# Query bias moved from a TensorE preparation job to VectorE multiply-and-reduce, with the preparation jobs renumbered

A Trainium2 kernel in raw Bass, reviewed for correctness before it was run.

## The reference

~~~python
import numpy as np
import jax
import jax.numpy as jnp
def _softmax(x, axis=-1):
    return jax.nn.softmax(x, axis=axis)
def _gelu(x):
    return jax.nn.gelu(x, approximate=True)
def _silu(x):
    return jax.nn.silu(x)
def _sigmoid(x):
    return jax.nn.sigmoid(x)
def _layernorm(x, axis=-1, eps=1e-05):
    m = jnp.mean(x, axis=axis, keepdims=True)
    v = jnp.var(x, axis=axis, keepdims=True)
    return (x - m) / jnp.sqrt(v + eps)
def _scatter_add(tgt, idx, src, axis=0):
    return tgt.at[idx].add(src)
def _segment_sum(src, seg, n):
    return jax.ops.segment_sum(src, seg, n)
kernel_name = 'mk_xattn_seq_d2_seqx_r2_52002c'
def setup_inputs(seed: int=0):
    np.random.seed(seed)
    _w = jnp.asarray
    def _rec_inputs():
        import jax
        import jax.numpy as jnp
        _rk = jax.random.key(seed)
        x = -0.0005207 + 1.001 * jax.random.normal(jax.random.fold_in(_rk, 1), (2, 2048, 512), jnp.float32)
        _lenS = 2048 - jax.random.randint(jax.random.fold_in(_rk, 7), (2,), 0, max(1, 2048 // 4) + 1, jnp.int32)
        _lenS2 = 77 - jax.random.randint(jax.random.fold_in(_rk, 8), (2,), 0, max(1, 77 // 4) + 1, jnp.int32)
        _ctx_1024P = jax.random.normal(jax.random.fold_in(_rk, 11), (2, 16, 512), jnp.float32)
        _ctx_1024c = jax.random.dirichlet(jax.random.fold_in(_rk, 511), 0.3 * jnp.ones((16,), jnp.float32), (2, 77))
        _ctx_1024t = jnp.einsum('bsk,bkd->bsd', _ctx_1024c, _ctx_1024P)
        _ctx_1024t = _ctx_1024t * jax.lax.rsqrt(jnp.mean(jnp.square(_ctx_1024t)) + 1e-12) * 0.953939
        ctx_1024 = 4.13588e-05 + 0.999923 * (_ctx_1024t + 0.3 * jax.random.normal(jax.random.fold_in(_rk, 611), (2, 77, 512), jnp.float32))
        itok_S_0_4092 = jax.random.randint(jax.random.fold_in(_rk, 12), (2048,), 0, 4093, jnp.int32)
        return (x, ctx_1024, itok_S_0_4092)
    x, ctx_1024, itok_S_0_4092 = _rec_inputs()
    def _L0_xattn_setup():
        import jax, jax.numpy as jnp
        import numpy as np
        B, Q, K, D, H = (2, 512, 2048, 512, 16)
        DH = D // H
        LN_EPS = 1e-05
        def char_aware_mask(wb, cb, q_len, k_len):
            ws, we = (wb[:-1], wb[1:])
            nW = ws.shape[0]
            cs = cb[ws]
            ce = cb[we - 1]
            q = jnp.arange(q_len)
            i = jnp.clip(jnp.searchsorted(wb, q, side='right') - 1, 0, nW - 1)
            valid = (q >= ws[i]) & (q < we[i])
            j = jnp.arange(k_len)[None, :]
            in_char = (j >= cs[i][:, None]) & (j < ce[i][:, None])
            ps = ws[jnp.maximum(i - 1, 0)]
            in_prev = (i > 0)[:, None] & (j >= ps[:, None]) & (j < ws[i][:, None])
            ns = we[i]
            ne = wb[jnp.minimum(i + 2, nW)]
            in_next = (i < nW - 1)[:, None] & (j >= ns[:, None]) & (j < ne[:, None])
            return (valid[:, None] & (in_char | in_prev | in_next)).astype(jnp.float32)
        key = jax.random.key(seed)
        ks = jax.random.split(key, 10)
        queries = jax.random.normal(ks[0], (B, Q, D), jnp.float32)
        keys = jax.random.normal(ks[1], (B, K, D), jnp.float32)
        values = jax.random.normal(ks[2], (B, K, D), jnp.float32)
        word_boundaries = jnp.arange(0, Q + 1, 8, dtype=jnp.int32)
        char_boundaries = jnp.sort(jax.random.randint(ks[3], (Q,), 0, K + 1, dtype=jnp.int32))
        s = 0.02
        ln_gamma = jnp.ones((D,), jnp.float32)
        ln_beta = jnp.zeros((D,), jnp.float32)
        in_proj_w = jax.random.normal(ks[4], (3 * D, D), jnp.float32) * s
        in_proj_b = jnp.zeros((3 * D,), jnp.float32)
        out_w = jax.random.normal(ks[5], (D, D), jnp.float32) * s
        out_b = jnp.zeros((D,), jnp.float32)
        return dict(queries=queries, keys=keys, values=values, word_boundaries=word_boundaries, char_boundaries=char_boundaries, ln_gamma=ln_gamma, ln_beta=ln_beta, in_proj_w=in_proj_w, in_proj_b=in_proj_b, out_w=out_w, out_b=out_b)
    _L0_xattn_all = _L0_xattn_setup()
    _L0_xattn_in = {k: v for k, v in _L0_xattn_all.items() if k in ('word_boundaries', 'ln_gamma', 'ln_beta', 'in_proj_w', 'in_proj_b', 'out_w', 'out_b')}
    del _L0_xattn_all
    def _L1_xattn_setup():
        import jax, jax.numpy as jnp
        import numpy as np
        MODEL_DIM = 512
        NUM_HEADS = 8
        B, L = (16, 1024)
        key = jax.random.key(seed)
        ks = jax.random.split(key, 12)
        s = 1.0 / np.sqrt(MODEL_DIM)
        d = MODEL_DIM
        return {'query': jax.random.normal(ks[0], (B, L, d), jnp.float32), 'key_': jax.random.normal(ks[1], (B, L, d), jnp.float32), 'value': jax.random.normal(ks[2], (B, L, d), jnp.float32), 'Wq': jax.random.uniform(ks[3], (d, d), jnp.float32, -s, s), 'bq': jax.random.uniform(ks[4], (d,), jnp.float32, -s, s), 'Wk': jax.random.uniform(ks[5], (d, d), jnp.float32, -s, s), 'bk': jax.random.uniform(ks[6], (d,), jnp.float32, -s, s), 'Wv': jax.random.uniform(ks[7], (d, d), jnp.float32, -s, s), 'bv': jax.random.uniform(ks[8], (d,), jnp.float32, -s, s), 'Wo': jax.random.uniform(ks[9], (d, d), jnp.float32, -s, s), 'bo': jax.random.uniform(ks[10], (d,), jnp.float32, -s, s)}
    _L1_xattn_all = _L1_xattn_setup()
    _L1_xattn_in = {k: v for k, v in _L1_xattn_all.items() if k in ('Wq', 'bq', 'Wk', 'bk', 'Wv', 'bv', 'Wo', 'bo')}
    del _L1_xattn_all
    return {'x': x, 'ctx_1024': ctx_1024, 'itok_S_0_4092': itok_S_0_4092, 'L0_xattn_word_boundaries': _L0_xattn_in['word_boundaries'], 'L0_xattn_ln_gamma': _L0_xattn_in['ln_gamma'], 'L0_xattn_ln_beta': _L0_xattn_in['ln_beta'], 'L0_xattn_in_proj_w': _L0_xattn_in['in_proj_w'], 'L0_xattn_in_proj_b': _L0_xattn_in['in_proj_b'], 'L0_xattn_out_w': _L0_xattn_in['out_w'], 'L0_xattn_out_b': _L0_xattn_in['out_b'], 'L1_xattn_Wq': _L1_xattn_in['Wq'], 'L1_xattn_bq': _L1_xattn_in['bq'], 'L1_xattn_Wk': _L1_xattn_in['Wk'], 'L1_xattn_bk': _L1_xattn_in['bk'], 'L1_xattn_Wv': _L1_xattn_in['Wv'], 'L1_xattn_bv': _L1_xattn_in['bv'], 'L1_xattn_Wo': _L1_xattn_in['Wo'], 'L1_xattn_bo': _L1_xattn_in['bo']}
def reference(x, ctx_1024, itok_S_0_4092, L0_xattn_word_boundaries, L0_xattn_ln_gamma, L0_xattn_ln_beta, L0_xattn_in_proj_w, L0_xattn_in_proj_b, L0_xattn_out_w, L0_xattn_out_b, L1_xattn_Wq, L1_xattn_bq, L1_xattn_Wk, L1_xattn_bk, L1_xattn_Wv, L1_xattn_bv, L1_xattn_Wo, L1_xattn_bo):
    import jax
    import jax.numpy as jnp
    def _L0_xattn_ref(queries, keys, values, word_boundaries, char_boundaries, ln_gamma, ln_beta, in_proj_w, in_proj_b, out_w, out_b):
        import jax, jax.numpy as jnp
        import numpy as np
        B, Q, K, D, H = (2, 512, 2048, 512, 16)
        DH = D // H
        LN_EPS = 1e-05
        def char_aware_mask(wb, cb, q_len, k_len):
            ws, we = (wb[:-1], wb[1:])
            nW = ws.shape[0]
            cs = cb[ws]
            ce = cb[we - 1]
            q = jnp.arange(q_len)
            i = jnp.clip(jnp.searchsorted(wb, q, side='right') - 1, 0, nW - 1)
            valid = (q >= ws[i]) & (q < we[i])
            j = jnp.arange(k_len)[None, :]
            in_char = (j >= cs[i][:, None]) & (j < ce[i][:, None])
            ps = ws[jnp.maximum(i - 1, 0)]
            in_prev = (i > 0)[:, None] & (j >= ps[:, None]) & (j < ws[i][:, None])
            ns = we[i]
            ne = wb[jnp.minimum(i + 2, nW)]
            in_next = (i < nW - 1)[:, None] & (j >= ns[:, None]) & (j < ne[:, None])
            return (valid[:, None] & (in_char | in_prev | in_next)).astype(jnp.float32)
        b, q_len, d = queries.shape
        k_len = keys.shape[1]
        mask = char_aware_mask(word_boundaries, char_boundaries, q_len, k_len)
        mu = jnp.mean(queries, axis=-1, keepdims=True)
        var = jnp.var(queries, axis=-1, keepdims=True)
        x = (queries - mu) * jax.lax.rsqrt(var + LN_EPS) * ln_gamma + ln_beta
        wq, wk, wv = jnp.split(in_proj_w, 3, axis=0)
        bq, bk, bv = jnp.split(in_proj_b, 3)
        qh = (x @ wq.T + bq).reshape(b, q_len, H, DH)
        kh = (keys @ wk.T + bk).reshape(b, k_len, H, DH)
        vh = (values @ wv.T + bv).reshape(b, k_len, H, DH)
        scale = 1.0 / jnp.sqrt(jnp.asarray(DH, queries.dtype))
        scores = jnp.einsum('bqhd,bkhd->bhqk', qh * scale, kh) + mask[None, None]
        attn = jax.nn.softmax(scores, axis=-1)
        ctx = jnp.einsum('bhqk,bkhd->bqhd', attn, vh).reshape(b, q_len, d)
        out = ctx @ out_w.T + out_b
        return queries + out
    def _L1_xattn_ref(query, key_, value, Wq, bq, Wk, bk, Wv, bv, Wo, bo):
        import jax, jax.numpy as jnp
        import numpy as np
        MODEL_DIM = 512
        NUM_HEADS = 8
        B, L = (16, 1024)
        residual = query
        q = jnp.einsum('bld,de->ble', query, Wq) + bq
        k = jnp.einsum('bld,de->ble', key_, Wk) + bk
        v = jnp.einsum('bld,de->ble', value, Wv) + bv
        scale = (MODEL_DIM // NUM_HEADS) ** (-0.5)
        attn = jnp.einsum('bqd,bkd->bqk', q, k) * scale
        attn = jax.nn.softmax(attn, axis=-1)
        ctx = jnp.einsum('bqk,bkd->bqd', attn, v)
        out = jnp.einsum('bld,de->ble', ctx, Wo) + bo
        return residual + out
    x = _L0_xattn_ref(x, ctx_1024, ctx_1024, L0_xattn_word_boundaries, itok_S_0_4092, L0_xattn_ln_gamma, L0_xattn_ln_beta, L0_xattn_in_proj_w, L0_xattn_in_proj_b, L0_xattn_out_w, L0_xattn_out_b)
    x = _L1_xattn_ref(x, ctx_1024, ctx_1024, L1_xattn_Wq, L1_xattn_bq, L1_xattn_Wk, L1_xattn_bk, L1_xattn_Wv, L1_xattn_bv, L1_xattn_Wo, L1_xattn_bo)
    return x
_drawn_inputs = setup_inputs
def setup_inputs(seed=0):
    import zlib
    import numpy as np
    out = dict(_drawn_inputs(seed))
    spreads = {'L0_xattn_ln_gamma': (1.0, 0.6),
     'L0_xattn_ln_beta': (0.0, 0.8),
     'L0_xattn_in_proj_b': (0.0, 0.1),
     'L0_xattn_out_b': (0.0, 0.1)}
    factors = {'L1_xattn_bq': 8.0, 'L1_xattn_bk': 8.0, 'L1_xattn_bv': 4.008}
    for name, (base, spread) in spreads.items():
        noise = np.random.default_rng([zlib.crc32(name.encode()), seed]).standard_normal(out[name].shape)
        drawn = base * np.exp(spread * noise) if base else spread * noise
        out[name] = jnp.asarray(drawn.astype(out[name].dtype))
    for name, factor in factors.items():
        out[name] = (out[name] * factor).astype(out[name].dtype)
    return out
~~~

## The kernel before

This version passed the check below.

Parts that the change does not touch are left out, as marked.

~~~python
from contextlib import ExitStack
import concourse.bass as bass
from concourse import mybir
ALU = mybir.AluOpType
ACT = mybir.ActivationFunctionType
AX = mybir.AxisListType
F32 = mybir.dt.float32
F32R = mybir.dt.float32r
F16 = mybir.dt.float16
BF16 = mybir.dt.bfloat16
I32 = mybir.dt.int32
P = 128
EPS = 1e-5
def two_cross_attentions(
    nc: bass.Bass,
    x: bass.AP,
    ctx_in: bass.AP,
    char_bounds: bass.AP,
    word_bounds: bass.AP,
    gamma: bass.AP,
    beta: bass.AP,
    w_in: bass.AP,
# ... lines 23 to 34 left out
):
    B, S, D = x.shape
    J = ctx_in.shape[1]
    H = 16
    DH = D // H
    KT = D // P
    HPT = P // DH
    W = word_bounds.shape[0] - 1
    T = 512
    SUB = T // P
    QT = S // T
    NT = B * QT
    NCB = char_bounds.shape[0]
    CC = NCB // P
    SCALE0 = float(DH) ** -0.5
    SCALE1 = float(D // 8) ** -0.5
    GJ = HPT * J
    BJ = B * J
    NV = 9
    AHEAD = 2
    NPROB = HPT + AHEAD
# ... lines 56 to 58 left out
    with ExitStack() as ctx:
        def sem(name):
            return ctx.enter_context(nc.semaphore(name))
        def keep(name, shape, dt):
            return ctx.enter_context(nc.sbuf_tensor(name, shape, dt))
# ... lines 64 to 87 left out
        banks = ctx.enter_context(nc.psum_tensor("banks", [P, 8, 512], F32))
# ... lines 89 to 98 left out
        with ExitStack() as prep:
            def tmp(name, shape, dt):
                return prep.enter_context(nc.sbuf_tensor(name, shape, dt))
# ... lines 102 to 119 left out
            with ExitStack() as early:
                pick = early.enter_context(nc.sbuf_tensor("pick", [P, CC, 2 * W], BF16))
# ... lines 122 to 124 left out
            gs = tmp("gs", [P, KT], F32)
            cb_i = tmp("cb_i", [CC, P], I32)
            cb_f = tmp("cb_f", [CC, P], F32)
            cb_c = tmp("cb_c", [P, CC], BF16)
            wb_i = tmp("wb_i", [P, W + 1], I32)
            wb32 = tmp("wb32", [P, W + 1], F32)
            widx = tmp("widx", [P, 2 * W], F32)
            widx2 = tmp("widx2", [P, 2 * W], F32)
            kcol = tmp("kcol", [P, CC], F32)
            wcol_i = tmp("wcol_i", [W, 4], I32)
            wcol = tmp("wcol", [W, 4], F32)
            ce_cs = tmp("ce_cs", [P, 1], F32)
            ce_cs2 = tmp("ce_cs2", [P, 1], F32)
            p1ones = tmp("p1ones", [P, 2], F32)
            dve_mark = tmp("dve_mark", [P, 1], F32)
            cend = tmp("cend", [W, 1], F32)
            ge = tmp("ge", [W, 3, J], F32)
            rng = tmp("rng", [W, 3, J], F32)
            wT0 = tmp("wT0", [P, KT, D], F32)
            ctxT0 = tmp("ctxT0", [P, KT, BJ], F32)
            v0T = tmp("v0T", [P, KT, BJ], F32)
        with ExitStack() as last_only:
            rd_last = last_only.enter_context(nc.sbuf_tensor("rd_last", [P, 2, T], F32))
        zT_hi = keep("zT_hi", [P, KT, T], F32R)
        zT_lo = keep("zT_lo", [P, KT, T], F32R)
# ... lines 150 to 153 left out
        with ExitStack() as heads_only:
            prob = heads_only.enter_context(nc.sbuf_tensor("prob", [J, NPROB, T], F32))
        assert NPROB == 6
        begun = keep("begun", [W, T], F32)
        rd = keep("rd", [P, T], F32)
# ... lines 159 to 164 left out
        with ExitStack() as z_only:
            z = z_only.enter_context(nc.sbuf_tensor("z", [P, SUB, D], F32))
# ... lines 167 to 179 left out
        s_ctx = sem("s_ctx")
        s_wq = sem("s_wq")
        s_wk = sem("s_wk")
        s_wv = sem("s_wv")
        s_w1 = [sem(f"s_w1_{i}") for i in range(5)]
        s_bias1 = sem("s_bias1")
        s_kstack = sem("s_kstack")
        const_ready = sem("const_ready")
        job_done = sem("job_done")
        act_took = sem("act_took")
        dve_took = sem("dve_took")
        pool_step = sem("pool_step")
        cb_ready = sem("cb_ready")
        gs_ready = sem("gs_ready")
        hi_done = sem("hi_done")
        wo_split = sem("wo_split")
        prep_lo = sem("prep_lo")
        wq_split = sem("wq_split")
        k_split = sem("k_split")
        kdiag_done = sem("kdiag_done")
        v0T_done = sem("v0T_done")
        v0T_ready = sem("v0T_ready")
        v0_done = sem("v0_done")
        v0_ready = sem("v0_ready")
        prep_step = sem("prep_step")
        bq1_ready = sem("bq1_ready")
        pick_ready = sem("pick_ready")
        act_prepared = sem("act_prepared")
        dve_prepared = sem("dve_prepared")
        x_loaded = [[sem(f"x_loaded{i}_{sub}") for sub in range(SUB)] for i in range(2)]
# ... lines 210 to 246 left out
        p1Tlo_ready = sem("p1Tlo_ready")
        out_done = sem("out_done")
        out_ready = sem("out_ready")
        def at(t, per, c):
            return t * per + c
        JCTX = 0
        JWK = JCTX + 2
        JV = JWK + KT
        JK = JV + 1
        JWQ = JK + KT
        JWQ1 = JWQ + KT
        JK1 = JWQ1 + KT
        JQB = JK1 + KT
        JM = JQB + 1
        JP = JM + KT
        JV1 = JP + 1
        JWO = JV1 + KT
        JVWT = JWO + KT
        JVW = JVWT + KT
        JW2 = JVW + B
        JCOL = JW2 + KT
        JC = JCOL + 1
        JWV = JC + 1
        NJ = JWV + KT
        assert JV % 2 == 0 and JQB % 2 == 1 and JP % 2 == 0
        ACT_JOBS = (NJ + 1) // 2
        NCONST = 8 + KT + 2 * B
        SCORE_BANKS = [(0, 1, 7)[h % 3] for h in range(H - HPT)] + [0, 1] * (HPT // 2)
        TURN_BANKS = (7, 7, 0, 1)
        MAX_BANKS = (2, 7, 0, 1)
        V_BQ, V_BK, V_GAMMA, V_BETA, V_BOUT, V_BQ1, V_BK1, V_BV1, V_BV = range(NV)
        def taken(eng, n):
            if n % 2 == 0:
                eng.wait_ge(act_took, n // 2 + 1)
            else:
                eng.wait_ge(dve_took, n // 2 + 1)
        def vcol(v, k):
            return vcols[:, v * KT + k:v * KT + k + 1]
        block = ctx.enter_context(nc.Block())
        @block.sync
        def _(sp):
            w_in_v = w_in.rearrange("(t p) d -> p t d", p=P)
            def rows(dst, src, signal):
                sp.dma_start(dst[:, :, :], src.rearrange("(t p) d -> p t d", p=P)).then_inc(signal, 16)
            sp.dma_start(ctx_sb[:, :, :], ctx_in.rearrange("b j d -> j b d")).then_inc(s_ctx, 16)
            sp.dma_start(w_in_sb[:, KT:2 * KT, :], w_in_v[:, KT:2 * KT, :]).then_inc(s_wk, 16)
            vecs = [b_in[0:D], b_in[D:2 * D], gamma, beta, b_out, bq1, bk1, bv1, b_in[2 * D:3 * D]]
            for n, v in enumerate(vecs):
                sp.dma_start(vrows[n * KT:(n + 1) * KT, :], v.rearrange("(k p) -> k p", p=P)).then_inc(s_vec, 16)
            sp.dma_start(cb_i[:, :], char_bounds.rearrange("(c p) -> c p", p=P)).then_inc(s_vec, 16)
            sp.dma_start(w_in_sb[:, 0:KT, :], w_in_v[:, 0:KT, :]).then_inc(s_wq, 16)
            rows(wq1_sb, wq1, s_w1[0])
            wb = word_bounds.rearrange("(w o) -> w o", o=1)
            with nc.allow_non_contiguous_dma(reason="65 word boundaries, one per partition"):
                for dst, src in (((0, W, 0), (0, W)), ((0, W, 1), (1, W + 1)),
                                 ((0, 1, 2), (0, 1)), ((1, W, 2), (0, W - 1)),
                                 ((0, W - 1, 3), (2, W + 1)), ((W - 1, W, 3), (W, W + 1))):
                    sp.dma_start(wcol_i[dst[0]:dst[1], dst[2]:dst[2] + 1], wb[src[0]:src[1], :]).then_inc(s_word, 16)
            sp.dma_start(wb_i[:, :], word_bounds.rearrange("(o w) -> o w", o=1).broadcast_to([P, W + 1])).then_inc(s_word, 16)
            for sub in range(SUB):
                sp.dma_start(xs[0][:, sub, :], x_t[0, 0, :, sub]).then_inc(x_loaded[0][sub], 16)
            sp.wait_ge(job_done, JWK + KT)
            rows(wk1_sb, wk1, s_w1[1])
            rows(wv1_sb, wv1, s_w1[2])
            rows(w_out_sb, w_out, s_w1[3])
            sp.wait_ge(job_done, JWQ + KT)
            rows(wo1_sb, wo1, s_w1[4])
            sp.dma_start(w_in_sb[:, 2 * KT:3 * KT, :], w_in_v[:, 2 * KT:3 * KT, :]).then_inc(s_wv, 16)
            sp.wait_ge(k_split, 1)
            for slot, src in enumerate((kT_hi, kT_hi, kT_lo)):
                for a in range(HPT):
                    for b in range(B):
                        sp.dma_start(kstack[DH * slot:DH * (slot + 1), b, a::HPT, :].bitcast(F32),
                                     src[DH * a:DH * (a + 1), :, b, :].bitcast(F32)).then_inc(s_kstack, 16)
            sp.wait_ge(job_done, JM + KT)
            for b in range(B):
                sp.dma_start(vw1[J:J + 1, b, :], bo1.rearrange("(o d) -> o d", o=1)).then_inc(s_bias1, 16)
                sp.dma_start(vw1[J + 1:J + 2, b, :], b_out.rearrange("(o d) -> o d", o=1)).then_inc(s_bias1, 16)
            for sub in range(SUB):
                sp.dma_start(xs[1][:, sub, :], x_t[1, 0, :, sub]).then_inc(x_loaded[1][sub], 16)
            def load(t_prev, q, s):
                for sub in range(SUB):
                    sp.wait_ge(x_stored[sub], at(t_prev, 16, 16))
                    sp.dma_start(xs[s][:, sub, :], x_t[s, q, :, sub]).then_inc(x_loaded[s][sub], 16)
            def stack(t, halves=1):
                ks = KT // halves
                for k0 in range(0, KT, ks):
                    sp.wait_ge(qlo_ready, at(t, KT, k0 + ks))
                    sp.wait_ge(qhi_ready, at(t, KT, k0 + ks))
                    for slot, src in enumerate((q_hi, q_lo, q_hi)):
                        for a in range(HPT):
                            sp.dma_start(qstack[DH * slot:DH * (slot + 1), a + k0 * HPT:(k0 + ks) * HPT:HPT, :].bitcast(F32),
                                         src[DH * a:DH * (a + 1), k0:k0 + ks, :].bitcast(F32))\
                              .then_inc(stack_loaded, 16)
            def spread_max(t):
                sp.wait_ge(mrows_ready, at(t, 1, 1))
                for i in range(2):
                    sp.dma_start(qstack[96:P, i * H // 2:(i + 1) * H // 2, :].bitcast(F32),
                                 mrows[:, :].unsqueeze(1).broadcast_to([2 * H, H // 2, T])).then_inc(mrows_spread[i], 16)
            def store(t, q, s):
                for sub in range(SUB):
                    sp.wait_ge(out_ready, at(t, SUB, SUB + sub + 1))
                    sp.dma_start(out_t[s, q, :, sub], xs[s][:, sub, :]).then_inc(x_stored[sub], 16)
            stack(0, halves=2)
            spread_max(0)
# ... lines 352 to 363 left out
            for sub in range(SUB):
                sp.wait_ge(x_stored[sub], 16 * NT)
        @block.gpsimd
        def _(pool):
            n = 0
            def link(ins):
                nonlocal n
                n += 1
# ... lines 372 to 417 left out
        def _(pe):
            def job(n):
                if n >= 8:
                    taken(pe, n - 8)
                return bank[n % 8]
            def turn_weight(n0, src, row0, k):
                b = job(n0 + k)
                for e in range(KT):
                    last = pe.transpose(b[:, e * P:(e + 1) * P], src[:, row0 + e, k * P:(k + 1) * P], ident[:, :])
                last.then_inc(job_done, 1)
            def product(n, terms, shape):
                b = job(n)
                for i, (l, r) in enumerate(terms):
                    last = pe.matmul(b[0:shape[0], 0:shape[1]], l, r, start=i == 0, stop=i == len(terms) - 1)
                last.then_inc(job_done, 1)
            def mf(k):
                return m_f[:, k, :, :].rearrange("p b j -> p (b j)")
            pe.wait_ge(const_ready, 1)
            pe.wait_ge(s_ctx, 16)
            for n in range(2):
                b = job(JCTX + n)
                for kk in range(2):
                    for bb in range(B):
                        k = 2 * n + kk
                        last = pe.transpose(b[:, kk * BJ + bb * J:kk * BJ + (bb + 1) * J],
                                            ctx_sb[:, bb, k * P:(k + 1) * P], ident[0:J, 0:J])
                last.then_inc(job_done, 1)
            pe.wait_ge(s_wk, 16)
            for k in range(KT):
                turn_weight(JWK, w_in_sb, KT, k)
            pe.wait_ge(s_vec, 16 * (NV + 1))
            b = job(JV)
            pe.wait_ge(cb_ready, 1)
            pe.transpose(b[:, 0:NV * KT], vrows[:, :], ident[0:NV * KT, 0:NV * KT])
            pe.transpose(b[:, NV * KT:NV * KT + CC], cb_f[:, :], ident[0:CC, 0:CC]).then_inc(job_done, 1)
            for n in (JWK + 3, JWK + 2, JCTX, JCTX + 1):
                taken(pe, n)
            for m in range(KT):
                product(JK + m, [(wT1[:, k, m * P:(m + 1) * P], ctxT0[:, k, :]) for k in range(KT)], (P, BJ))
            pe.wait_ge(s_wq, 16)
            for k in range(KT):
                turn_weight(JWQ, w_in_sb, 0, k)
            pe.wait_ge(s_w1[0], 16)
            for k in range(KT):
                turn_weight(JWQ1, wq1_sb, 0, k)
            pe.wait_ge(s_w1[1], 16)
            for m in range(KT):
                product(JK1 + m, [(wk1_sb[:, k, m * P:(m + 1) * P], ctxT0[:, k, :]) for k in range(KT)], (P, BJ))
            taken(pe, JWQ + 3)
            taken(pe, JWQ + 2)
            taken(pe, JV)
            b = job(JQB)
            for m in range(KT):
                for k in range(KT):
                    last = pe.matmul(b[:, m:m + 1], wT0[:, k, m * P:(m + 1) * P], vcol(V_BETA, k),
                                     start=k == 0, stop=k == KT - 1)
            last.then_inc(job_done, 1)
            taken(pe, JK1 + 3)
            taken(pe, JK1 + 2)
            for m in range(KT):
                product(JM + m, [(wT1[:, k, m * P:(m + 1) * P], k1T[:, k, :]) for k in range(KT)], (P, BJ))
            pe.wait_ge(pick_ready, CC)
            b = job(JP)
            for c in range(CC):
                last = pe.matmul(b[:, 0:1], pick[:, c, :], cb_c[:, c:c + 1], start=c == 0, stop=c == CC - 1)
            last.then_inc(job_done, 1)
            pe.wait_ge(s_w1[2], 16)
            for m in range(KT):
                product(JV1 + m, [(wv1_sb[:, k, m * P:(m + 1) * P], ctxT0[:, k, :]) for k in range(KT)], (P, BJ))
            pe.wait_ge(s_w1[3], 16)
            for k in range(KT):
                turn_weight(JWO, w_out_sb, 0, k)
            taken(pe, JV1 + 3)
            taken(pe, JV1 + 2)
            pe.wait_ge(s_w1[4], 16)
            for m in range(KT):
                product(JVWT + m, [(wo1_sb[:, k, m * P:(m + 1) * P], v1T[:, k, :]) for k in range(KT)], (P, BJ))
            for m in range(KT):
                taken(pe, JVWT + m)
            for bb in range(B):
                b = job(JVW + bb)
                for k in range(KT):
                    last = pe.transpose(b[0:J, k * P:(k + 1) * P], vwT[:, k, bb * J:(bb + 1) * J], ident[:, :])
                last.then_inc(job_done, 1)
            taken(pe, JM + 3)
            taken(pe, JM + 2)
            for m in range(KT):
# ... lines 505 to 509 left out
            for bb in range(B):
                for k in range(KT):
                    pe.matmul(b[0:J, bb:bb + 1], m_f[:, k, bb, :], vcol(V_BOUT, k), start=k == 0, stop=False)
                for k in range(KT):
                    last = pe.matmul(b[0:J, bb:bb + 1], k1T[:, k, bb * J:(bb + 1) * J], bq1_cols[:, k:k + 1],
                                     start=False, stop=k == KT - 1)
            last.then_inc(job_done, 1)
            pe.wait_ge(s_wv, 16)
            for k in range(KT):
# ... lines 519 to 628 left out
            def out_part(t, sub, ks):
                for k in ks:
                    for l, r in ((0, 0), (0, 1), (1, 0)):
                        pe.matmul(bank[3 + sub][:, :], aT[l][:, k, sub * P:(sub + 1) * P], wo[r][:, k, :],
                                  start=k == 0 and l + r == 0, stop=False)
            def out_proj(t, sub):
                out_part(t, sub, range(KT))
# ... lines 636 to 640 left out
            def second_out(t, s, sub):
# ... lines 642 to 646 left out
                pe.matmul(bank[3 + sub][:, :], p1T_lo[:, part], vw1_hi[:, s, :],
                          start=False, stop=True).then_inc(out_done, 1)
            def v0_transposed(m):
                for k in range(KT):
                    last = pe.matmul(bank[3 + m][:, 0:BJ], wT0[:, k, m * P:(m + 1) * P], ctxT0[:, k, :],
                                     start=k == 0, stop=k == KT - 1)
                last.then_inc(v0T_done, 1)
            taken(pe, NJ - 1 - (NJ - 1 - 7) % 8)
            turn_z(0, 0, att[:, 0])
            for n in range(NJ - 8, NJ):
                taken(pe, n)
            v0_transposed(0)
            turn_z(0, 1, att[:, 1])
            v0_transposed(1)
            turn_z(0, 2, att[:, 0])
            turn_z(0, 3, att[:, 1])
            pe.wait_ge(act_prepared, 1)
            pe.wait_ge(dve_prepared, 1)
            project_q(0, 0)
            max_scores(0, 0)
            v0_transposed(2)
            turn_max(0)
            v0_transposed(3)
            pe.wait_ge(v0T_ready, KT)
            for bb in range(B):
                for k in range(KT):
                    last = pe.transpose(bank[3 + bb][0:J, k * P:(k + 1) * P], v0T[:, k, bb * J:(bb + 1) * J],
                                        ident[:, :])
                last.then_inc(v0_done, 1)
# ... lines 676 to 678 left out
            def tile(t, q, s, more=True):
# ... lines 680 to 682 left out
                for g in range(KT):
                    for h in range(g * HPT + AHEAD, min((g + 1) * HPT + AHEAD, H)):
                        scores(t, q, s, h)
                    if more and g == KT - 2:
                        pe.wait_ge(prob_ready, at(t, H, (g + 1) * HPT))
                        turn_z(n, 0)
                    if more and g == KT - 1:
                        turn_z(n, 1)
                        pe.wait_ge(prob_ready, at(t, H, H - 1))
# ... lines 692 to 758 left out
        def _(act):
            def take(n):
                act.wait_ge(job_done, n + 1)
                if n == JV:
                    b = bank[JV % 8]
                    act.activation(cb_c[:, :], b[:, NV * KT:NV * KT + CC], ACT.Copy).then_inc(cb_ready, 1)
                    act.activation(vcols[:, :], b[:, 0:NV * KT], ACT.Copy).then_inc(act_took, 1)
                    return
                dst, src, bias, factor = takes(n)
# ... lines 768 to 770 left out
                else:
                    act.activation(dst, src, ACT.Copy, scale=1.0 if factor is None else factor)\
                       .then_inc(act_took, 1)
            def take_all(j0, j1):
                for n in range(j0 + j0 % 2, j1, 2):
                    take(n)
            take_all(JCTX, JWQ)
            for n in range(JK, JK + KT):
                taken(act, n)
            act.activation(kT_hi[:, :, :, :], kT[:, :, :, :], ACT.Copy).then_inc(hi_done, 1)
            take_all(JWQ, JWQ1)
            act.wait_ge(gs_ready, 1)
            for k in range(KT):
                taken(act, JWQ + k)
                act.activation(wqT_hi[:, k, :], wT0[:, k, :], ACT.Copy, scale=gs[:, k:k + 1]).then_inc(hi_done, 1)
            take_all(JWQ1, JK1)
            act.wait_ge(const_ready, 4)
            act.wait_ge(hi_done, 1)
            for b in range(B):
                for a in range(HPT):
                    rows = slice(DH * a, DH * (a + 1))
                    act.activation(kdiag_hi[rows, b, :, a * J:(a + 1) * J], kT_hi[rows, :, b, :], ACT.Copy)\
                       .then_inc(kdiag_done, 1)
            take_all(JK1, JP)
            for n in range(JM, JM + KT):
                taken(act, n)
            act.activation(m_hi[:, :, :, :], m_f[:, :, :, :], ACT.Copy).then_inc(hi_done, 1)
            take_all(JP, JWO)
            act.wait_ge(wq_split, KT)
            take_all(JWO, JVWT)
            act.wait_ge(k_split, 1)
            take_all(JVWT, JVW)
            for k in range(KT):
                taken(act, JWO + k)
                act.activation(woT_hi[:, k, :], wT0[:, k, :], ACT.Copy).then_inc(hi_done, 1)
            take_all(JVW, JW2)
            taken(act, JVW)
            taken(act, JVW + 1)
            act.wait_ge(s_bias1, 16 * 2 * B)
            act.activation(vw1_hi[:, :, :], vw1, ACT.Copy).then_inc(hi_done, 1)
            take_all(JW2, JCOL)
            for n in range(JW2, JW2 + KT):
                taken(act, n)
            act.activation(w2_hi[:, :, :, :], w2_f[:, :, :, :], ACT.Copy).then_inc(hi_done, 1)
            take_all(JCOL, JWV)
            act.wait_ge(wo_split, KT)
            take_all(JWV, NJ)
            act.wait_ge(act_took, ACT_JOBS)
            act.wait_ge(hi_done, 2 * KT + 4)
            act.activation(ce_cs2[:, :], ce_cs[:, :], ACT.Copy).then_inc(act_prepared, 1)
            def z_high(t, sub):
                act.wait_ge(z_turned, at(t, SUB, sub + 1))
                act.activation(zT_hi[:, :, sub * P:(sub + 1) * P],
                               bank[TURN_BANKS[sub]][:, :].rearrange("p (k c) -> p k c", k=KT), ACT.Copy).then_inc(zhi_ready, 1)
            def q_high(t, s, before=None):
                for m in range(KT):
                    if before is not None and m >= 2:
                        att_high(before, m - 2)
                    act.wait_ge(q_done, at(t, KT, m + 1))
                    act.activation(q_hi[:, m, :], bank[m % 3][:, :], ACT.Identity,
                                   bias=q_bias[:, m:m + 1]).then_inc(qhi_ready, 1)
                act.wait_ge(s1z_done, at(t, 1, 1))
                act.activation(s1z[:, s, :], bank[1][0:J, :], ACT.Copy).then_inc(s1z_ready, 1)
            def max_rows(t):
                act.wait_ge(mx_turned, at(t, 1, 1))
                act.activation(mrows[:, :], bank[1][0:2 * H, :], ACT.Copy).then_inc(mrows_ready, 1)
            def att_high(t, g):
                act.wait_ge(att_ready, at(t, KT, g + 1))
                act.activation(attT_hi[:, g, :], att[:, g % 2, :], ACT.Copy).then_inc(atthi_ready, 1)
            act.wait_ge(s_kstack, 16 * 3 * HPT * B)
            act.wait_ge(dve_prepared, 1)
# ... lines 842 to 849 left out
            act.wait_ge(v0_done, 1)
            act.activation(v0[:, 0, :], bank[3][0:J, :], ACT.Copy).then_inc(v0_ready, 1)
            def tile(t, s, more=True):
                n, ns = t + 1, 1 - s
# ... lines 854 to 878 left out
                act.wait_ge(p1_turned, at(t, 1, 1))
                act.activation(p1T_hi[:, :], bank[7][0:J + 2, :], ACT.Copy).then_inc(p1Thi_ready, 1)
            with act.Fori(0, QT - 1) as i:
                for s in range(2):
                    tile(2 * i + s, s)
            tile(NT - 2, 0)
            tile(NT - 1, 1, more=False)
        @block.vector
        def _(dve):
            nprep = 0
            def link(ins):
                nonlocal nprep
                nprep += 1
                ins.then_inc(prep_step, 1)
                dve.wait_ge(prep_step, nprep)
            def take(n):
                dve.wait_ge(job_done, n + 1)
                if n == JQB:
                    link(dve.tensor_tensor(q_bias[:, :], bank[n % 8][:, 0:KT],
                                           vcols[:, V_BQ * KT:(V_BQ + 1) * KT], ALU.add))
                    dve.tensor_scalar(q_bias[:, :], q_bias[:, :], SCALE0, None, ALU.mult).then_inc(dve_took, 1)
                    return
                dst, src, bias, factor = takes(n)
                if bias is not None:
                    dve.tensor_scalar(dst, src, bias, None, ALU.add).then_inc(dve_took, 1)
                elif factor is not None:
                    dve.tensor_scalar(dst, src, factor, None, ALU.mult).then_inc(dve_took, 1)
                else:
                    dve.tensor_copy(dst, src).then_inc(dve_took, 1)
            cnt = [0]
            base = [0]
            def count(ins):
                cnt[0] += 1
                ins.then_inc(step, 1)
# ... lines 913 to 919 left out
            def normalise(t, q, s):
# ... lines 921 to 933 left out
                dve.scalar_tensor_tensor(out=veps[:, :], in0=mdiff[:, :], scalar=0.25, in1=veps[:, :],
                                         op0=ALU.mult, op1=ALU.add).then_inc(veps_ready, 1)
                dve.wait_ge(rstd_ready, at(t, 1, 1))
                own(dve.reciprocal(std[s][:, :], rstd[:, :]))
            def z_part(t, s, sub, dst=None):
                dve.tensor_scalar(z[:, sub, :] if dst is None else dst, xs[s][:, sub, :], mean[s][:, sub:sub + 1], rstd[:, sub:sub + 1],
                                  ALU.subtract, ALU.mult).then_inc(z_ready, 1)
            def z_low(t, sub):
                dve.wait_ge(zhi_ready, at(t, SUB, sub + 1))
# ... lines 943 to 945 left out
            def q_low(t, m):
                dve.wait_ge(qhi_ready, at(t, KT, m + 1))
                dve.scalar_tensor_tensor(out=q_lo[:, m, :], in0=bank[m % 3][:, :], scalar=q_bias[:, m:m + 1],
                                         in1=q_hi[:, m, :], op0=ALU.add, op1=ALU.subtract).then_inc(qlo_ready, 1)
            def take_max(t, us=range(SUB * KT)):
                for u in us:
# ... lines 952 to 961 left out
            def one_hot():
                own(dve.tensor_scalar(begun[:, :], tok[:, :], wlo[:, :], None, ALU.is_ge))
                dve.scalar_tensor_tensor(out=onehot[0:W, :], in0=tok[:, :], scalar=whi[:, :], in1=begun[:, :],
                                         op0=ALU.is_lt, op1=ALU.mult).then_inc(onehot_ready, 1)
            def invert(t):
                dve.wait_ge(group_used, at(t, KT, KT))
                dve.reciprocal(rd[:, :], bank[2][:, :]).then_inc(rd_ready, 1)
            def divide_last(t, g):
# ... lines 970 to 974 left out
                if g >= 2:
                    dve.wait_ge(attlo_ready, at(t, KT, g - 1))
                dve.tensor_tensor(att[:, g % 2, :], bank[3 + g][:, :], rd_last[:, g % 2, :], ALU.mult).then_inc(att_ready, 1)
                if g in (1, 2):
                    att_low(t, g - 1)
            def divide(t, g):
                own(dve.stream_shuffle(att[:, g % 2, :], rd[:, :], [g] * DH))
                dve.tensor_tensor(att[:, g % 2, :], bank[3 + g][:, :], att[:, g % 2, :], ALU.mult).then_inc(att_ready, 1)
            def att_low(t, g):
                dve.wait_ge(atthi_ready, at(t, KT, g + 1))
                dve.tensor_tensor(attT_lo[:, g, :], att[:, g % 2, :], attT_hi[:, g, :],
                                  ALU.subtract).then_inc(attlo_ready, 1)
            def take_all(j0, j1):
                for n in range(j0 + 1 - j0 % 2, j1, 2):
                    take(n)
            def pick_chunks(c0, c1):
                for c in range(c0, c1):
                    dve.tensor_scalar(pick[:, c, :], widx[:, :], kcol[:, c:c + 1], None, ALU.is_equal)\
                       .then_inc(pick_ready, 1)
            take_all(JCTX, JV)
            dve.wait_ge(s_vec, 16 * (NV + 1))
            dve.tensor_scalar(cb_f[:, :], cb_i[:, :], 0, J, ALU.max, ALU.min).then_inc(cb_ready, 1)
            taken(dve, JV)
            dve.tensor_copy(bv_cols[:, :], vcols[:, V_BV * KT:(V_BV + 1) * KT]).then_inc(prep_lo, 1)
            dve.tensor_scalar(gs[:, :], vcols[:, V_GAMMA * KT:(V_GAMMA + 1) * KT], SCALE0, None,
                              ALU.mult).then_inc(gs_ready, 1)
            take_all(JK, JWQ)
            dve.wait_ge(hi_done, 1)
            dve.tensor_tensor(kT_lo[:, :, :, :], kT[:, :, :, :], kT_hi[:, :, :, :], ALU.subtract).then_inc(k_split, 1)
            take_all(JWQ, JWQ1)
            dve.wait_ge(gs_ready, 1)
            for k in range(KT):
                dve.wait_ge(hi_done, 2 + k)
                dve.scalar_tensor_tensor(out=wqT_lo[:, k, :], in0=wT0[:, k, :], scalar=gs[:, k:k + 1],
                                         in1=wqT_hi[:, k, :], op0=ALU.mult, op1=ALU.subtract).then_inc(wq_split, 1)
            dve.wait_ge(const_ready, 6)
            dve.wait_ge(s_word, 16 * 7)
            link(dve.tensor_copy(wb32[:, :], wb_i[:, :]))
            dve.tensor_copy(widx[:, 0:W], wb32[:, 0:W])
            link(dve.tensor_scalar(widx[:, W:2 * W], wb32[:, 1:W + 1], 1.0, None, ALU.subtract))
            link(dve.tensor_scalar(widx2[:, :], widx[:, :], 0.0, float(NCB), ALU.is_lt, ALU.mult))
            link(dve.tensor_tensor(widx2[:, :], widx2[:, :], widx[:, :], ALU.add))
            link(dve.tensor_scalar(widx[:, :], widx2[:, :], 0.0, float(NCB - 1), ALU.max, ALU.min))
            take_all(JWQ1, JK1)
            pick_chunks(0, CC // 2)
            take_all(JK1, JQB)
            take(JQB)
            pick_chunks(CC // 2, CC)
            dve.tensor_scalar(bq1_cols[:, :], vcols[:, V_BQ1 * KT:(V_BQ1 + 1) * KT], SCALE1, None, ALU.mult)\
               .then_inc(bq1_ready, 1)
            take_all(JM, JP)
            dve.wait_ge(hi_done, KT + 2)
            dve.tensor_tensor(m_lo[:, :, :, :], m_f[:, :, :, :], m_hi[:, :, :, :], ALU.subtract).then_inc(prep_lo, 1)
            dve.wait_ge(const_ready, 4)
            dve.wait_ge(k_split, 1)
            for b in range(B):
                for a in range(HPT):
                    rows = slice(DH * a, DH * (a + 1))
                    dve.tensor_copy(kdiag_lo[rows, b, :, a * J:(a + 1) * J], kT_lo[rows, :, b, :])\
                       .then_inc(kdiag_done, 1)
            take_all(JV1, JWO)
            normalise(0, 0, 0)
            z_part(0, 0, 0, att[:, 0, :])
            z_part(0, 0, 1, att[:, 1, :])
            take_all(JWO, JVW)
            for k in range(KT):
                dve.wait_ge(hi_done, KT + 3 + k)
                dve.tensor_tensor(woT_lo[:, k, :], wT0[:, k, :], woT_hi[:, k, :], ALU.subtract).then_inc(wo_split, 1)
            take_all(JVW, JW2)
            link(dve.tensor_copy(wcol[:, :], wcol_i[:, :]))
            taken(dve, JP)
            link(dve.tensor_copy(cend[:, :], ce_cs[W:2 * W, :]))
            link(dve.tensor_copy(wlo[:, :], wcol[:, 0:1]))
            link(dve.tensor_copy(whi[:, :], wcol[:, 1:2]))
            bounds = ((ce_cs[0:W, :], cend[:, :]), (wcol[:, 2:3], wcol[:, 0:1]), (wcol[:, 1:2], wcol[:, 3:4]))
            for r, (lo, hi) in enumerate(bounds):
# ... lines 1051 to 1064 left out
            dve.wait_ge(wo_split, KT)
            dve.wait_ge(dve_took, NJ - ACT_JOBS)
            dve.memset(p1ones[:, :], 1.0).then_inc(out_ready, SUB)
            dve.wait_ge(out_ready, SUB)
# ... lines 1069 to 1090 left out
            NSTEP = 2 * (SUB + 6 + 1 + 2 * SUB + 1 + SUB + 2 + KT) + 3
            def tile(t, q, s, more=True):
# ... lines 1093 to 1128 left out
                own(dve.tensor_tensor(sc1, sc1b[:, :, :],
                                      bank[0][:, 0:SUB * J].rearrange("p (s j) -> p s j", s=SUB), ALU.add))
                dve.tensor_reduce(nmax1[:, :], sc1, AX.X, ALU.max, negate=True).then_inc(nmax1_ready, 1)
                dve.wait_ge(e1_ready, at(t, SUB, SUB))
                own(dve.reciprocal(rsum1[:, :], sum1[:, :]))
# ... lines 1134 to 1142 left out
                for sub in range(SUB):
                    dve.wait_ge(out_done, at(t, SUB, sub + 1))
                    dve.tensor_tensor(xs[s][:, sub, :], bank[3 + sub][:, :], xs[s][:, sub, :],
                                      ALU.add).then_inc(out_ready, 1)
            with dve.Fori(0, QT - 1) as i:
                base[0] = i * NSTEP + first
# ... lines 1149 to 1156 left out
_INS = ["x", "ctx_1024", "itok_S_0_4092", "L0_xattn_word_boundaries", "L0_xattn_ln_gamma", "L0_xattn_ln_beta",
# ... lines 1158 to 1160 left out
def kernel(**inputs):
# ... lines 1162 to 1167 left out
    for name in _INS:
        a = _np.ascontiguousarray(inputs[name])
        arrays[f"in_{name}_dram"] = a
        args.append(nc.dram_tensor(f"in_{name}_dram", a.shape, _mybir.dt.from_np(a.dtype), kind="ExternalInput").ap())
    shape = tuple(inputs["x"].shape)
    args.append(nc.dram_tensor("out_0_dram", shape, _mybir.dt.float32, kind="ExternalOutput").ap())
# ... lines 1174 to 1177 left out
~~~

## The change

The folded query bias, beta times the query weight plus the projection bias, used to be a set of sixteen one-column matmuls forming job `JQB`. The change computes it on VectorE from the untransposed weight: each row block of `w_in_sb` is multiplied by a broadcast `beta_rows`, and pairs of blocks are reduced into `q_bias`. TensorE then no longer reads the turned query weight before the `JM` products. Job numbers after `JK1` move down by one, and the first-tile preparation is adjusted to match.

~~~diff
--- before.py
+++ after.py
@@ -133,9 +133,10 @@
             kcol = tmp("kcol", [P, CC], F32)
             wcol_i = tmp("wcol_i", [W, 4], I32)
             wcol = tmp("wcol", [W, 4], F32)
             ce_cs = tmp("ce_cs", [P, 1], F32)
-            ce_cs2 = tmp("ce_cs2", [P, 1], F32)
+            act_mark = tmp("act_mark", [P, 1], F32)
+            beta_rows = tmp("beta_rows", [P, D], F32)
             p1ones = tmp("p1ones", [P, 2], F32)
             dve_mark = tmp("dve_mark", [P, 1], F32)
             cend = tmp("cend", [W, 1], F32)
             ge = tmp("ge", [W, 3, J], F32)
@@ -193,8 +194,10 @@
         gs_ready = sem("gs_ready")
         hi_done = sem("hi_done")
         wo_split = sem("wo_split")
         prep_lo = sem("prep_lo")
+        qb_step = sem("qb_step")
+        qb_step2 = sem("qb_step2")
         wq_split = sem("wq_split")
         k_split = sem("k_split")
         kdiag_done = sem("kdiag_done")
         v0T_done = sem("v0T_done")
@@ -255,10 +258,9 @@
         JK = JV + 1
         JWQ = JK + KT
         JWQ1 = JWQ + KT
         JK1 = JWQ1 + KT
-        JQB = JK1 + KT
-        JM = JQB + 1
+        JM = JK1 + KT
         JP = JM + KT
         JV1 = JP + 1
         JWO = JV1 + KT
         JVWT = JWO + KT
@@ -267,9 +269,9 @@
         JCOL = JW2 + KT
         JC = JCOL + 1
         JWV = JC + 1
         NJ = JWV + KT
-        assert JV % 2 == 0 and JQB % 2 == 1 and JP % 2 == 0
+        assert JV % 2 == 0
         ACT_JOBS = (NJ + 1) // 2
         NCONST = 8 + KT + 2 * B
         SCORE_BANKS = [(0, 1, 7)[h % 3] for h in range(H - HPT)] + [0, 1] * (HPT // 2)
         TURN_BANKS = (7, 7, 0, 1)
@@ -294,8 +296,9 @@
             for n, v in enumerate(vecs):
                 sp.dma_start(vrows[n * KT:(n + 1) * KT, :], v.rearrange("(k p) -> k p", p=P)).then_inc(s_vec, 16)
             sp.dma_start(cb_i[:, :], char_bounds.rearrange("(c p) -> c p", p=P)).then_inc(s_vec, 16)
             sp.dma_start(w_in_sb[:, 0:KT, :], w_in_v[:, 0:KT, :]).then_inc(s_wq, 16)
+            sp.dma_start(beta_rows[:, :], beta.rearrange("(o d) -> o d", o=1).broadcast_to([P, D])).then_inc(s_wq, 16)
             rows(wq1_sb, wq1, s_w1[0])
             wb = word_bounds.rearrange("(w o) -> w o", o=1)
             with nc.allow_non_contiguous_dma(reason="65 word boundaries, one per partition"):
                 for dst, src in (((0, W, 0), (0, W)), ((0, W, 1), (1, W + 1)),
@@ -309,8 +312,9 @@
             rows(wk1_sb, wk1, s_w1[1])
             rows(wv1_sb, wv1, s_w1[2])
             rows(w_out_sb, w_out, s_w1[3])
             sp.wait_ge(job_done, JWQ + KT)
+            sp.wait_ge(qb_step, KT)
             rows(wo1_sb, wo1, s_w1[4])
             sp.dma_start(w_in_sb[:, 2 * KT:3 * KT, :], w_in_v[:, 2 * KT:3 * KT, :]).then_inc(s_wv, 16)
             sp.wait_ge(k_split, 1)
             for slot, src in enumerate((kT_hi, kT_hi, kT_lo)):
@@ -453,26 +457,18 @@
             for n in (JWK + 3, JWK + 2, JCTX, JCTX + 1):
                 taken(pe, n)
             for m in range(KT):
                 product(JK + m, [(wT1[:, k, m * P:(m + 1) * P], ctxT0[:, k, :]) for k in range(KT)], (P, BJ))
-            pe.wait_ge(s_wq, 16)
+            pe.wait_ge(s_wq, 32)
             for k in range(KT):
                 turn_weight(JWQ, w_in_sb, 0, k)
             pe.wait_ge(s_w1[0], 16)
             for k in range(KT):
                 turn_weight(JWQ1, wq1_sb, 0, k)
             pe.wait_ge(s_w1[1], 16)
             for m in range(KT):
                 product(JK1 + m, [(wk1_sb[:, k, m * P:(m + 1) * P], ctxT0[:, k, :]) for k in range(KT)], (P, BJ))
-            taken(pe, JWQ + 3)
-            taken(pe, JWQ + 2)
             taken(pe, JV)
-            b = job(JQB)
-            for m in range(KT):
-                for k in range(KT):
-                    last = pe.matmul(b[:, m:m + 1], wT0[:, k, m * P:(m + 1) * P], vcol(V_BETA, k),
-                                     start=k == 0, stop=k == KT - 1)
-            last.then_inc(job_done, 1)
             taken(pe, JK1 + 3)
             taken(pe, JK1 + 2)
             for m in range(KT):
                 product(JM + m, [(wT1[:, k, m * P:(m + 1) * P], k1T[:, k, :]) for k in range(KT)], (P, BJ))
@@ -656,11 +652,11 @@
             for n in range(NJ - 8, NJ):
                 taken(pe, n)
             v0_transposed(0)
             turn_z(0, 1, att[:, 1])
-            v0_transposed(1)
             turn_z(0, 2, att[:, 0])
             turn_z(0, 3, att[:, 1])
+            v0_transposed(1)
             pe.wait_ge(act_prepared, 1)
             pe.wait_ge(dve_prepared, 1)
             project_q(0, 0)
             max_scores(0, 0)
@@ -816,9 +812,9 @@
             act.wait_ge(wo_split, KT)
             take_all(JWV, NJ)
             act.wait_ge(act_took, ACT_JOBS)
             act.wait_ge(hi_done, 2 * KT + 4)
-            act.activation(ce_cs2[:, :], ce_cs[:, :], ACT.Copy).then_inc(act_prepared, 1)
+            act.activation(act_mark[:, :], vcols[:, 0:1], ACT.Copy).then_inc(act_prepared, 1)
             def z_high(t, sub):
                 act.wait_ge(z_turned, at(t, SUB, sub + 1))
                 act.activation(zT_hi[:, :, sub * P:(sub + 1) * P],
                                bank[TURN_BANKS[sub]][:, :].rearrange("p (k c) -> p k c", k=KT), ACT.Copy).then_inc(zhi_ready, 1)
@@ -892,13 +888,8 @@
                 ins.then_inc(prep_step, 1)
                 dve.wait_ge(prep_step, nprep)
             def take(n):
                 dve.wait_ge(job_done, n + 1)
-                if n == JQB:
-                    link(dve.tensor_tensor(q_bias[:, :], bank[n % 8][:, 0:KT],
-                                           vcols[:, V_BQ * KT:(V_BQ + 1) * KT], ALU.add))
-                    dve.tensor_scalar(q_bias[:, :], q_bias[:, :], SCALE0, None, ALU.mult).then_inc(dve_took, 1)
-                    return
                 dst, src, bias, factor = takes(n)
                 if bias is not None:
                     dve.tensor_scalar(dst, src, bias, None, ALU.add).then_inc(dve_took, 1)
                 elif factor is not None:
@@ -997,9 +988,18 @@
             taken(dve, JV)
             dve.tensor_copy(bv_cols[:, :], vcols[:, V_BV * KT:(V_BV + 1) * KT]).then_inc(prep_lo, 1)
             dve.tensor_scalar(gs[:, :], vcols[:, V_GAMMA * KT:(V_GAMMA + 1) * KT], SCALE0, None,
                               ALU.mult).then_inc(gs_ready, 1)
-            take_all(JK, JWQ)
+            dve.wait_ge(s_wq, 32)
+            for m in range(KT):
+                dve.tensor_tensor(att[:, m % 2, :], w_in_sb[:, m, :], beta_rows[:, :], ALU.mult).then_inc(qb_step, 1)
+                if m % 2:
+                    take(JK + m - JK % 2)
+                    dve.wait_ge(qb_step, m + 1)
+                    dve.tensor_reduce(q_bias[:, m - 1:m + 1], att[:, :, :], AX.X, ALU.add).then_inc(qb_step2, 1)
+                    dve.wait_ge(qb_step2, m // 2 + 1)
+            link(dve.tensor_tensor(q_bias[:, :], q_bias[:, :], vcols[:, V_BQ * KT:(V_BQ + 1) * KT], ALU.add))
+            link(dve.tensor_scalar(q_bias[:, :], q_bias[:, :], SCALE0, None, ALU.mult))
             dve.wait_ge(hi_done, 1)
             dve.tensor_tensor(kT_lo[:, :, :, :], kT[:, :, :, :], kT_hi[:, :, :, :], ALU.subtract).then_inc(k_split, 1)
             take_all(JWQ, JWQ1)
             dve.wait_ge(gs_ready, 1)
@@ -1016,10 +1016,9 @@
             link(dve.tensor_tensor(widx2[:, :], widx2[:, :], widx[:, :], ALU.add))
             link(dve.tensor_scalar(widx[:, :], widx2[:, :], 0.0, float(NCB - 1), ALU.max, ALU.min))
             take_all(JWQ1, JK1)
             pick_chunks(0, CC // 2)
-            take_all(JK1, JQB)
-            take(JQB)
+            take_all(JK1, JM)
             pick_chunks(CC // 2, CC)
             dve.tensor_scalar(bq1_cols[:, :], vcols[:, V_BQ1 * KT:(V_BQ1 + 1) * KT], SCALE1, None, ALU.mult)\
                .then_inc(bq1_ready, 1)
             take_all(JM, JP)
~~~

## The check

The check is the build for the chip, then a run in the instruction-level simulator with its race detector on. The run must end, and the outputs must be finite and agree with the reference within bounds. The ways it can end:

A. it passes
B. a data race: two accesses to the same memory (SBUF, PSUM or DRAM) that nothing orders, a PSUM bank conflict among them
C. a semaphore race: a wait that different increments can meet, or an increment or clear that is not ordered with a wait and can change what the wait sees
D. deadlock or hang: instructions wait on each other for ever, whether the build finds the cycle, the simulator stops, or the run times out
E. NaN or inf turns up in an output or on the way
F. wrong values: finite, but they differ from the reference by more than the check allows
G. a read of memory that was never written or still holds another tile's data, or an access out of bounds
H. the build refuses the kernel: no space, an operand or instruction that the hardware rules do not allow, or a check of the builder such as low-precision accumulation
I. the chip stops the program with an error

## The review, before the run

**Job numbering and who drains each job (highest risk).** With KT = 4 and B = 2 the new numbers are JV=6, JK=7, JWQ=11, JWQ1=15, JK1=19, JM=23, JP=27, JV1=28, JWO=32, JVWT=36, JVW=40, JW2=42, JCOL=46, JC=47, JWV=48, NJ=52. Even jobs belong to ScalarE and odd jobs to VectorE, through `taken` and the two `take_all` helpers. JP was 28 (ScalarE) and is now 27 (VectorE). The assert that held `JP % 2 == 0` was dropped.

ScalarE:
- `take_all(JK1, JP)` gives 20, 22, 24, 26.
- `take_all(JP, JWO)` starts at 27 + 1 and gives 28, 30. It does not take 27, which is right for the new parity.

VectorE:
- 1, 3, 5 come from `take_all(JCTX, JV)`.
- `take(JK + m - JK % 2)` gives 7 and 9.
- The next four calls give 11, 13; 15, 17; 19, 21; 23, 25. The last is `take_all(JM, JP)`, which stops before 27.
- The next call is `take_all(JV1, JWO)`, giving 29, 31. Nothing in between takes 27.

So no engine drains job JP. `ce_cs` is never filled, and `dve_took` runs one short from there on.

**Consequence, with counts.** After job 25 `dve_took` is 13; after 29 and 31 it is 15.
- TensorE `job(35)` waits `taken(27)`, which is 14. Job 29 satisfies it.
- `taken(pe, JV1 + 3)` needs 16, and VectorE's take of 33 supplies it.
- VectorE then takes 35, 37, 39 and reaches 19.
- TensorE finishes jobs 36 to 39, so `job_done` is 40. It then runs `for m in range(KT): taken(pe, JVWT + m)`, and m = 3 is job 39, which needs `dve_took >= 20`.
- VectorE passes the `woT_lo` loop. ScalarE feeds that loop: its waits for 33 and 35 need 17 and 18, both met.
- VectorE then enters `take_all(JVW, JW2)`, which is `take(41)`, waiting `job_done >= 42`.
- ScalarE waits for job 40, so `job_done >= 41`.

TensorE cannot issue job 40 until `dve_took` reaches 20, and VectorE cannot increment it until job 41 is done. That is a cycle. `dve.wait_ge(dve_took, NJ - ACT_JOBS)` would also ask for 26 from 25 takes. The unwritten `ce_cs` would be read at `cend`, but that line lies after the stall.

**Races before the stall.** A missing increment only makes later VectorE waits stricter, so no bank is released early. Bank 3, holding job 27, is rewritten by job 35 with no reader outstanding.

**New bias computation.**
- `beta_rows` and the query weight both signal `s_wq`. Both waiters use the full 32: safe.
- `att` multiplies are followed by `dve.wait_ge(qb_step, m + 1)` before the reduce. The `qb_step2` wait precedes the next overwrite of `att`. The Trainium skill's VectorE page says a same-engine read after write needs such a semaphore; it is present.
- `q_bias` add and scale are linked through `prep_step`. `vcols` is ordered by `taken(dve, JV)`.
- Row block m of `w_in_sb` holds output features m·128+p, so the free-axis sum is the right bias column. Scaling by `SCALE0` follows the bias add, as before.
- `rows(wo1_sb, ...)` now also waits `qb_step` at KT, which protects the weight rows that VectorE reads: safe.
- Removing the `JWQ` waits before JM is fine, since TensorE no longer reads `wT0` there.

**Other edits.** `act_mark` reads `vcols`, which ScalarE wrote itself and whose increment it has waited for: safe. Moving `v0_transposed(1)` only reorders TensorE work. `beta_rows` adds 2 KiB per partition. Its fit, and whether `att` shares bytes with early weight buffers, depend on lines left out; these are the remaining doubts.

**Least trusted place:** `take_all(JM, JP)` on VectorE, followed by `take_all(JV1, JWO)`, with JP now odd.

A 3%, B 4%, C 1%, D 87%, E 1%, F 1%, G 1%, H 2%, I 0%.

Forecast: D.

## The result

The version deadlocked.

~~~text
DeadlockException: Deadlock detected!
simulate(): machine quiescent with 9 timeline(s) still parked — deadlock:
  core 0 I-121: parked on SemWait { wait: SyncWait { sync_type: semaphore, id: 159, ant_name: Some("qlo_ready"), wait_mode: sem_ge_imm, wait_value: Some(2), wait_reg: None }, receive_overhead_ns: 0 }
  core 0 I-2457: parked on SemWait { wait: SyncWait { sync_type: semaphore, id: 114, ant_name: Some("job_done"), wait_mode: sem_ge_imm, wait_value: Some(41), wait_reg: None }, receive_overhead_ns: 8 }
  core 0 I-2460: parked on DeviceAcquire { device: Engine { engine: Activation, component: WAIT_STAGE }, role: OTHER, parts: DeviceParts { mask: 65535, mode: 0 } }
  core 0 I-3063: parked on SemWait { wait: SyncWait { sync_type: semaphore, id: 114, ant_name: Some("job_done"), wait_mode: sem_ge_imm, wait_value: Some(42), wait_reg: None }, receive_overhead_ns: 7 }
  core 0 I-3064: parked on DeviceAcquire { device: Engine { engine: DVE, component: WAIT_STAGE }, role: OTHER, parts: DeviceParts { mask: 65535, mode: 0 } }
  core 0 I-3066: parked on DeviceAcquire { device: Engine { engine: DVE, component: WAIT_STAGE }, role: OTHER, parts: DeviceParts { mask: 65535, mode: 0 } }
  core 0 I-424: parked on SemWait { wait: SyncWait { sync_type: semaphore, id: 155, ant_name: Some("zhi_ready"), wait_mode: sem_ge_imm, wait_value: Some(1), wait_reg: None }, receive_overhead_ns: 35 }
  core 0 I-427: parked on DeviceAcquire { device: Engine { engine: Pool, component: WAIT_STAGE }, role: OTHER, parts: DeviceParts { mask: 65535, mode: 0 } }
  core 0 I-680: parked on SemWait { wait: SyncWait { sync_type: semaphore, id: 116, ant_name: Some("dve_took"), wait_mode: sem_ge_imm, wait_value: Some(20), wait_reg: None }, receive_overhead_ns: 12 }
  Core 0: PE waits for DVE, DVE waits for PE.
  The program has branches, so an instruction said to be still to come may never run.
  Core 0: PE is stuck at I-680 (EventSemaphore, just before kernel.py:496): dve_took (Sem116) is 19 and must be >= 20. DVE I-3063 (TensorCopy, kernel.py:898) would add 1, but DVE is stuck at it; 5 more instructions would add to it.
  Core 0: DVE is stuck at I-3063 (TensorCopy, kernel.py:898): job_done (Sem114) is 40 and must be >= 42. PE I-684 (Matmult, kernel.py:496) would add 1, but comes 4 instructions after I-680, where PE is stuck; 11 more instructions would add to it.
  Core 0: ACT is stuck at I-2457 (Activation, kernel.py:768): job_done (Sem114) is 40 and must be >= 41. PE I-684 (Matmult, kernel.py:496) would add 1, but comes 4 instructions after I-680, where PE is stuck; 11 more instructions would add to it.
[cut]
~~~

## The repair

A later version passed the same check. Against the failing version:

~~~diff
--- before.py
+++ after.py
@@ -1025,19 +1025,19 @@
             dve.wait_ge(hi_done, KT + 2)
             dve.tensor_tensor(m_lo[:, :, :, :], m_f[:, :, :, :], m_hi[:, :, :, :], ALU.subtract).then_inc(prep_lo, 1)
             dve.wait_ge(const_ready, 4)
             dve.wait_ge(k_split, 1)
             for b in range(B):
                 for a in range(HPT):
                     rows = slice(DH * a, DH * (a + 1))
                     dve.tensor_copy(kdiag_lo[rows, b, :, a * J:(a + 1) * J], kT_lo[rows, :, b, :])\
                        .then_inc(kdiag_done, 1)
-            take_all(JV1, JWO)
+            take_all(JP, JWO)
             normalise(0, 0, 0)
             z_part(0, 0, 0, att[:, 0, :])
             z_part(0, 0, 1, att[:, 1, :])
             take_all(JWO, JVW)
             for k in range(KT):
                 dve.wait_ge(hi_done, KT + 3 + k)
                 dve.tensor_tensor(woT_lo[:, k, :], wT0[:, k, :], woT_hi[:, k, :], ALU.subtract).then_inc(wo_split, 1)
             take_all(JVW, JW2)
             link(dve.tensor_copy(wcol[:, :], wcol_i[:, :]))
~~~

## Why

**The fault.** The change removes job `JQB`, so every job from `JM` on moves down by one. `JP` goes from 28 to 27, and `JV1` from 29 to 28. Jobs are shared out by parity: `take_all` on ScalarE takes even numbers and `take_all` on VectorE takes odd ones. `JP` has therefore passed from ScalarE to VectorE.

The VectorE ranges on either side of `JP` were not changed to match. It calls `take_all(JM, JP)`, which gives 23 and 25, and next `take_all(JV1, JWO)`, which gives 29 and 31. The gap between them is job 27. It was harmless while `JP` was even, because ScalarE's ranges `take_all(JK1, JP)` and `take_all(JP, JWO)` meet at `JP`. Now ScalarE rightly skips 27 and VectorE never reaches it. The old assert `JP % 2 == 0` stated this dependence; the change dropped that term.

**The arithmetic.** `taken` turns an odd job number n into a wait for `n // 2 + 1` on `dve_took`, so it assumes that every lower odd job was taken.
- VectorE's takes are 1, 3, 5, then 7, 9, then 11, 13, 15, 17, 19, 21, 23, 25. That is 13.
- Then 29, 31, 33, 35, 37, 39 bring `dve_took` to 19. With job 27 it would be 20.

**The code order.**
- TensorE finishes job 39, which makes `job_done` 40. Next stands `for m in range(KT): taken(pe, JVWT + m)`. On m = 3 this waits for job 39, which means `dve_took` at 20. Jobs 40 and 41, the transposes of `vwT`, come after that loop.
- VectorE has already passed its take of 39 and the place where 27 belonged. Its next take is 41, in `take_all(JVW, JW2)`, with a wait for `job_done` at 42.
- ScalarE's next take is 40, waiting for `job_done` at 41.

So TensorE waits for VectorE's twentieth increment, and VectorE can give it only after job 41, which stands behind TensorE's wait. The report matches: "dve_took (Sem116) is 19 and must be >= 20" and "job_done (Sem114) is 40 and must be >= 42". It names the take at I-3063 and "5 more instructions" as able to add, so the program holds 19 + 6 = 25 VectorE takes. `NJ - ACT_JOBS` is 52 − 26 = 26, so `dve.wait_ge(dve_took, NJ - ACT_JOBS)` could not have been met either (not run).

The waits on `qlo_ready` and `zhi_ready` belong to the first-tile work behind this cycle and are not its cause.

**The repair.** One line changes: `take_all(JV1, JWO)` becomes `take_all(JP, JWO)` on VectorE. With `JP` = 27 it takes 27, 29 and 31. After job 39 the count is 20, TensorE passes, and the total is 26. This is a cure, because the missing drain of job 27 now takes place; no wait was loosened.

Had the count alone been made up, `taken(dve, JP)` would still have let VectorE read `ce_cs` for `cend` with no drain of `JP` before it (not run).

All the other lines of the change stand as they were in the version that passed, the new job numbers among them. The multiply-and-reduce for `q_bias`, `beta_rows`, `act_mark` and the move of `v0_transposed(1)` are not part of the cycle.

**Not settled.** The body of `takes` is left out above, so that job `JP` fills `ce_cs` is inferred from `taken(dve, JP)` standing just before the copies out of `ce_cs`.

## On a chip

It would hang on a chip too: the waits and increments are in the program itself, and `dve_took` cannot go beyond 19 there either. This rests on the code and on the Trainium skill's page "Debugging Trainium Hangs", which names an unsatisfiable set of semaphore waits as a cause of kernel hangs; nothing was run on a chip.

## The review in hindsight

The review was right, in the cause and in the letter. The deciding step was to recompute every job number and then list, engine by engine, which jobs the `take_all` calls around `JP` really cover: "So no engine drains job JP."

It then carried the count forward through the waits that would still be met: job 35's wait, `taken(pe, JV1 + 3)` and ScalarE's waits for 33 and 35. That located the first wait that could not be met, "m = 3 is job 39, which needs `dve_took >= 20`". The tool reports the same values: 19 against 20 on TensorE, 40 against 42 on VectorE, and 41 wanted by ScalarE.

Following the cycle to its first blocked wait is also what separated a deadlock from a read of unwritten `ce_cs`. The review placed that read after the stall. Its statement that the whole program has 25 takes for a wait of 26 agrees with the tool's count of instructions still able to add. The edits it judged safe stayed unchanged in the version that passed.

## What to carry to other kernels

When work items are dealt to engines by parity of a number, removing or inserting one item changes the owner of every later item. List again, for each engine, the exact items that its ranges cover, and check that consecutive ranges meet with no gap. A wait that computes its count from an item's number assumes that every earlier item of that engine was counted, so one skipped item can stall the kernel at a much later wait. If a change drops an assert about parity, find the code that relied on it.
